# A change to a kernel

A Trainium2 kernel in raw Bass. Each change is traced through the code before it is run; then its result is given, and at the end why.

## The inputs

From the reference program:

~~~python
kernel_name = 'mk_gps_d1_gnn_r8_8db45e'
~~~

The reference program's inputs, by name, type and shape:

~~~text
x: float32 [6250, 512]
src: int32 [100000]
dst: int32 [100000]
L0_gnn_W: float32 [512, 512]
L0_gnn_a_src: float32 [512]
L0_gnn_a_dst: float32 [512]
L0_gnn_bias: float32 [512]
L0_mix_Wqkv: float32 [1536, 512]
L0_mix_temperature: float32 [8, 1, 1]
L0_mix_Wproj: float32 [512, 512]
L0_mix_bproj: float32 [512]
L0_ffn_router_w: float32 [512, 8]
L0_ffn_w1: float32 [8, 512, 256]
L0_ffn_b1: float32 [8, 256]
L0_ffn_w2: float32 [8, 256, 512]
L0_ffn_b2: float32 [8, 512]
L0_ffn_gamma: float32 [8, 512]
L0_ffn_beta: float32 [8, 512]
~~~

## The kernel

This version passes the check below. Parts that the changes do not touch are left out, as marked.

~~~python
from contextlib import ExitStack
import numpy as np
import concourse.bass as bass
from concourse import mybir
F32 = mybir.dt.float32
BF16 = mybir.dt.bfloat16
I32 = mybir.dt.int32
U32 = mybir.dt.uint32
ALU = mybir.AluOpType
ACT = mybir.ActivationFunctionType
AX = mybir.AxisListType
ds = bass.ds
P = 128
N, D, E = 6250, 512, 100000
NT = -(-N // P)
NP = NT * P
# ... lines 17 to 22 left out
ET = EP // P
# ... lines 24 to 28 left out
NE, F = 8, 256
FC = F // P
ST = 2 * N // P + NE
assert ST % 2 == 1 and ST + 2 <= P
LN_EPS, FFN_EPS = 1e-5, 1e-6
NO_NODE = 9999
ROWP = ET // 8
RT = ET // ROWP
LT = 8
LC = ET // LT
assert LC % 2 == 0 and NT <= LC and LT * NT <= D
VISIT = 65536 // VT + 1
def const_layout():
    parts = {
        "ident": np.eye(P),
        "iota_row": np.tile(np.arange(P), (P, 1)),
# ... lines 45 to 51 stand in the diff
        "head_of_row": np.kron(np.eye(2 * KC), np.ones((HD, 1))).reshape(KC, P, 2 * KC).transpose(1, 0, 2).reshape(P, -1),
        "rows_of_head": np.pad(np.kron(np.eye(2 * KC), np.ones((1, HD))), ((0, P - 2 * KC), (0, 0))),
        "ones_row": np.ones((P, P)),
        "minus_half": np.full((P, 1), -0.5),
        "ln_eps": np.full((P, 1), LN_EPS),
        "ffn_eps": np.full((P, 1), FFN_EPS),
        "tile_base": np.arange(P)[:, None] * P,
        "edge_tile_id": np.tile(np.arange(ET), (P, 1)),
        "before": np.triu(np.ones((P, P)), 1),
        "real": (np.arange(NT)[None, :] * P + np.arange(P)[:, None] < N) * 1.0,
        "past_end": (np.arange(NT)[None, :] * P + np.arange(P)[:, None] >= N) * float(P * P),
    }
    at, out = {}, 0
    for name, a in parts.items():
        at[name] = (out, out + a.shape[1])
        out += a.shape[1]
    return np.concatenate([parts[n] for n in parts], 1).astype(np.float32), at
def tiles(eng, n=NT, r=2):
    assert n % r == 1
    with eng.Fori(0, n // r) as i:
        for s in range(r):
            yield r * i + s, s, i
    yield n - 1, 0, n // r
def tiles_behind(eng, n=NT):
    yield 0, 0, 0, None
    with eng.Fori(0, n // 2) as i:
        yield 2 * i + 1, 1, i, (2 * i, 0, i)
        yield 2 * i + 2, 0, i + 1, (2 * i + 1, 1, i)
def lagged(eng, n, depth, last=1, r=2):
    at = lambda tau: tuple((tau - k, (tau - k) % r, (tau - k) // r) if 0 <= tau - k < n else None for k in range(depth + 1))
    lo = depth + (n - last - depth) % r
    for tau in range(lo):
        yield at(tau)
    with eng.Fori(0, (n - last - lo) // r) as i:
        for q in range(r):
            yield tuple((r * i + (lo + q - k), (lo + q - k) % r, i + (lo + q - k) // r) for k in range(depth + 1))
    for tau in range(n - last, n + depth):
        yield at(tau)
class Steps:
    def __init__(self, eng, sem, k):
        self.eng, self.sem, self.k, self.base, self.n = eng, sem, k, 0, 0
# ... lines 93 to 96 left out
        self.n += 1
        ins.then_inc(self.sem, 1)
    def settle(self):
        self.eng.wait_ge(self.sem, self.base + self.n)
def gps_layer(nc, a, out):
    _, at = const_layout()
    dram = lambda name, shape, dt=F32: nc.dram_tensor(name, shape, dt).ap()
    h_rows = dram("h_rows", [NP, D])
    src_lo = dram("src_lo", [EP], BF16)
    lo_hi = dram("lo_hi", [2, ET])
# ... lines 107 to 113 stand in the diff
            return whole.enter_context(nc.semaphore(name))
        def sb(scope, name, shape, dt=F32):
            return scope.enter_context(nc.sbuf_tensor(name, shape, dt))
        def psum(scope, name, shape=(P, D), dt=F32):
            return scope.enter_context(nc.psum_tensor(name, list(shape), dt))
        held = {}
        def hold(eng, s, value):
            name = str(eng.engine)
            if name not in held:
                held[name] = sem(f"held_{len(held)}")
            eng.wait_ge(s, value)
            eng.sem_inc(held[name], 1)
        cst = sb(whole, "cst", list(a["consts"].shape))
        C = {n: cst[:, lo:hi] for n, (lo, hi) in at.items()}
# ... lines 128 to 130 left out
        qT = sb(graph, "qT", [P, KC, NP])
        src_col = sb(graph, "src_col", [P, ET], I32)
# ... lines 133 to 137 left out
        ranges = sb(graph, "ranges", [1, NT * 4], I32)
        w_self = sb(graph, "w_self", [P, NT])
        with ExitStack() as sc:
# ... lines 141 to 153 left out
            dst_i = sb(ps, "dst_i", [P, ET], I32)
            lin_i = sb(ps, "lin_i", [ROWP, EP // ROWP], I32)
# ... lines 156 to 166 left out
            with ps:
# ... lines 168 to 170 left out
                with nc.Block() as block:
# ... lines 172 to 192 left out
                    def _(pe):
# ... lines 194 to 200 left out
                        nc.tensor.matmul(off_ps[0:NT, 0:1], C["before"][0:NT, 0:NT], rout[:, 1:2],
                                         start=True, stop=True).then_inc(tri, 1)
                    @block.vector
                    def _(dve):
# ... lines 205 to 219 left out
                        base = C["tile_base"][0:NT, :]
                        cid = C["edge_tile_id"][0:NT, :]
                        step.done(nc.vector.tensor_scalar(rtmp[:], lohi_bc[:, 0, :], base, float(P - 1),
                                                          ALU.subtract, ALU.is_le))
                        step.settle()
                        step.done(nc.vector.scalar_tensor_tensor(rtmp[:], lohi_bc[:, 1, :], base, rtmp[:],
                                                                 ALU.is_ge, ALU.mult))
                        step.settle()
                        step.done(nc.vector.scalar_tensor_tensor(lohi_bc[:, 0, :], rtmp[:], -1000.0, cid,
                                                                 ALU.mult, ALU.add))
                        step.done(nc.vector.scalar_tensor_tensor(lohi_bc[:, 1, :], cid, 1.0, rtmp[:],
                                                                 ALU.add, ALU.mult))
# ... lines 232 to 235 left out
                        step.done(nc.vector.tensor_scalar(rout[:, 0:1], rout[:, 0:1], 1000.0, float(ET - 2 * VT),
                                                          ALU.add, ALU.min))
                        step.settle()
                        step.done(nc.vector.scalar_tensor_tensor(rout[:, 1:2], rout[:, 1:2], float(VT - 1), rout[:, 0:1],
                                                                 ALU.add, ALU.subtract))
                        step.settle()
                        step.done(nc.vector.tensor_scalar(rout[:, 1:2], rout[:, 1:2], 1.0 / VT, 0.5 / VT - 0.5, ALU.mult, ALU.add))
# ... lines 243 to 251 left out
                        step.done(nc.vector.scalar_tensor_tensor(rout[:, 2:3], off_ps[0:NT, 0:1], float(VT), rout[:, 0:1],
                                                                 ALU.mult, ALU.subtract))
                        step.done(nc.vector.scalar_tensor_tensor(rout[:, 3:4], rout[:, 1:2], float(VT), rout[:, 0:1],
                                                                 ALU.mult, ALU.add))
                        step.settle()
                        step.done(nc.vector.tensor_scalar(rout[:, 1:2], rout[:, 3:4], float(1 - VT), None, ALU.add))
# ... lines 258 to 261 left out
            with pj:
# ... lines 263 to 268 left out
                with ExitStack() as nm:
# ... lines 270 to 276 left out
                    with nc.Block() as block:
# ... lines 278 to 284 left out
                        def _(pool):
                            for t, s, i in tiles(pool, NT, XR):
                                pool.wait_ge(mv_ready, t + 1)
                                pool.wait_ge(ln_kept, t + 1)
                                nc.gpsimd.tensor_tensor(sd[s][:, 0:1], mv[s][:, 1:2], C["ln_eps"], ALU.add).then_inc(rstd_ready, 1)
                                pool.wait_ge(rstd_ready, 2 * t + 1)
                                nc.gpsimd.tensor_tensor(sd[s][:, 1:2], sd[s][:, 0:1], C["minus_half"], ALU.pow).then_inc(rstd_ready, 1)
                        @block.vector
                        def _(dve):
                            dve.sem_inc(ln_kept, XR)
                            dve.sem_inc(T_done, XR)
                            for now, back in lagged(dve, NT, 1, 1, XR):
# ... lines 297 to 303 left out
                                if back:
                                    t, s, i = back
# ... lines 306 to 308 left out
                                    nc.vector.tensor_scalar(xn[s][:], xb[s][:], mv[s][:, 0:1], sd[s][:, 1:2],
                                                            ALU.subtract, ALU.mult).then_inc(xn_ready, 1)
                                    nc.vector.tensor_scalar(ln_keep[:, ds(t, 1), 0], sd[s][:, 1:2], 1.0, None, ALU.add)
                                    nc.vector.scalar_tensor_tensor(ln_keep[:, ds(t, 1), 1], mv[s][:, 0:1], -1.0, sd[s][:, 1:2],
                                                                   ALU.mult, ALU.mult).then_inc(ln_kept, 1)
                        @block.tensor
                        def _(pe):
                            pe.sem_inc(e_kept, XR)
                            for now, back in lagged(pe, NT, 1, 1, XR):
                                if now:
# ... lines 319 to 321 left out
                                    for c in range(KC):
                                        last = nc.tensor.transpose(T_ps[s][:, c * P:(c + 1) * P], xn[s][:, c * P:(c + 1) * P], C["ident"])
                                    last.then_inc(T_done, 1)
                                if back:
                                    t, s, i = back
# ... lines 327 to 332 left out
                        def _(act):
                            act.sem_inc(xnT_ready, XR)
                            act.sem_inc(e_done, 2)
                            for now, back in lagged(act, NT, 1, 1, XR):
                                if now:
                                    t, s, i = now
                                    act.wait_ge(T_done, t + 1 + XR)
                                    act.wait_ge(xnT_kept, t - 1) if not isinstance(t, int) or t > 1 else None
# ... lines 341 to 344 left out
                                if back:
                                    t, s, i = back
# ... lines 347 to 367 left out
                with nc.Block() as block:
                    def rounds(eng):
                        with eng.Fori(0, NT // 2) as i:
                            for s in (0, 1):
                                yield 2 * i + s, s, i, True
                        for j in range(NT - 1, LC // 2):
                            yield j, j % 2, j // 2, j < NT
                    @block.sync
                    def _(sp):
# ... lines 377 to 383 left out
                        for j, s, i, has_node in rounds(sp):
                            if not isinstance(j, int) or j < LC // 2 - 2:
# ... lines 386 to 395 left out
                    def _(pool):
                        pool.wait_ge(low_step, 2)
                        nc.gpsimd.partition_all_reduce(lows[:, 0:1], lows[:, 1:2], P, bass.bass_isa.ReduceOp.max).then_inc(low_step, 1)
                        for j, s, i, has_node in rounds(pool):
                            if not isinstance(j, int) or j > 0:
                                pool.wait_ge(rows_done, 2 * j - 1 + 2)
                            hold(pool, lo_in[2 * s], 16 * i + 16)
                            nc.gpsimd.tensor_scalar(hot[0][:], lo_row[2 * s][:], C["iota_col"], None, ALU.is_equal).then_inc(hot_ready, 1)
                    @block.scalar
                    def _(act):
# ... lines 406 to 410 left out
                        for j, s, i, has_node in rounds(act):
                            act.wait_ge(rows_done, 2 * j + 2)
                            act.wait_ge(lo_in[2 * s + 1], 16 * i + 16)
                            nc.scalar.activation(hot[1][:], lo_row[2 * s + 1][:], ACT.Abs, bias=C["minus_col"]).then_inc(apart, 1)
                            if not isinstance(j, int) or j < NT - 1:
                                fetch(j + 1, 1 - s)
                            act.wait_ge(apart, j + 1)
                            nc.scalar.activation(hot[1][:], hot[1][:], ACT.Relu, bias=C["ones"], scale=-1.0).then_inc(hot_odd, 1)
# ... lines 419 to 440 left out
                    def _(dve):
# ... lines 442 to 444 left out
                        steps = Steps(dve, split, 0)
                        def step(ins):
                            steps.done(ins)
                            steps.settle()
# ... lines 449 to 455 left out
                        nc.vector.tensor_scalar(lows[:, 1:2], lows[:, 0:1], -1.0, None, ALU.mult).then_inc(low_step, 1)
                        dve.wait_ge(g_in, 16)
                        def masks(c, b):
                            cols = hi_col[:, ds(c * LT, LT)].unsqueeze(2).broadcast_to([P, LT, NT])
                            hold(dve, cols_ready, c + 1)
                            nc.vector.tensor_tensor(mask[b][:], cols, C["iota_row"][:, 0:NT].unsqueeze(1).broadcast_to([P, LT, NT]),
                                                    ALU.is_equal).then_inc(mask_ready, 1)
                        def picks(c, b):
                            dve.wait_ge(mask_ready, c + 1)
                            dve.wait_ge(rows_done, c + 3)
                            nc.vector.tensor_tensor(prod[b][:], mask[b][:], row_ps[b][:, 0:LT * NT].rearrange("p (j n) -> p j n", n=NT), ALU.mult).then_inc(rows_free, 1)
# ... lines 467 to 485 left out
                with nc.Block() as block:
                    @block.gpsimd
                    def _(pool):
                        for one in front_sems:
                            pool.sem_clear(one)
            def load_ranges(eng, t, n):
                _, found = nc.values_load_multi_w_load_instructions(ranges[:, ds(4 * t, 4 * n - 1)], [eng.engine], min_val=-ET, max_val=NT * ET,
# ... lines 493 to 495 left out
            def visit_ranges(eng):
                second = []
                def of(t):
                    if second:
                        return second.pop()
                    both = load_ranges(eng, t, 1 if isinstance(t, int) else 2)
# ... lines 502 to 506 left out
            with ExitStack() as pk:
# ... lines 508 to 532 left out
                with nc.Block() as block:
# ... lines 534 to 553 left out
                    def _(pool):
# ... lines 555 to 559 left out
                        for t, s, i in tiles(pool):
# ... lines 561 to 564 left out
                            nc.gpsimd.tensor_scalar(rest[s][:], rest[s][:], ln_now[:, 0:1], ln_now[:, 1:2], ALU.mult, ALU.add).then_inc(rest_step, 1)
# ... lines 566 to 572 left out
                    def _(dve):
# ... lines 574 to 578 left out
                        for t, s, i in tiles(dve):
# ... lines 580 to 582 left out
                            nc.vector.tensor_scalar(window[:], C["iota_row"], C["tile_start"][:, ds(t, 1)], None, ALU.add).then_inc(win_ready, 1)
# ... lines 584 to 607 left out
                        steps = Steps(dve, fin, 0)
                        steps.n = 1
                        def step(ins):
                            steps.done(ins)
                            steps.settle()
# ... lines 613 to 626 left out
                    def _(act):
# ... lines 628 to 632 left out
                        for one in (kb_ready, vb_ready, q_ready):
                            act.sem_inc(one, 2)
# ... lines 635 to 652 left out
                    def _(pe):
# ... lines 654 to 691 left out
                        nc.tensor.transpose(pq_ps[0:NT, P:2 * P], pq[:, 1, :], C["ident"]).then_inc(pq_ready, 1)
            with ExitStack() as fo:
# ... lines 694 to 698 left out
                with nc.Block() as block:
# ... lines 700 to 703 left out
                    def _(dve):
                        for c in range(KC):
                            nc.vector.scalar_tensor_tensor(abT[:, c, :], kv_ps[:, c * P:(c + 1) * P], temp[:, c:c + 1],
                                                           C["same_head"], ALU.mult, ALU.mult).then_inc(fold_dve, 1)
# ... lines 708 to 721 left out
        with ExitStack() as ag:
# ... lines 723 to 756 left out
            with nc.Block() as block:
                @block.sync
                def _(sp):
# ... lines 760 to 766 left out
                    for now, back, _, _, back4, _, back6 in lagged(sp, NT, 6):
                        if back:
                            t, s, i = back
# ... lines 770 to 777 left out
                        if back6:
                            t, s, i = back6
                            sp.wait_ge(xf_ready, t + 3)
                            sp.dma_start(xf_rows[ds(t * P, P), 0:D], xf[s][:]).then_inc(xf_out[s], 16)
                        if now:
                            t, s, i = now
                            first, limit, shift = range_of(t)
                            if not isinstance(t, int) or 0 < t < NT - 1:
# ... lines 786 to 797 left out
                def _(pool):
                    range_of = visit_ranges(pool)
                    for now, _, _, back3 in lagged(pool, NT, 3):
# ... lines 801 to 810 left out
                        if back3:
# ... lines 812 to 814 left out
                            nc.gpsimd.tensor_tensor(sd[s][:, 0:1], mv[s][:, 1:2], C["ln_eps"], ALU.add).then_inc(var_ready, 1)
                            pool.wait_ge(var_ready, t + 1)
                            nc.gpsimd.tensor_tensor(sd[s][:, 1:2], sd[s][:, 0:1], C["minus_half"], ALU.pow).then_inc(rstd_ready, 1)
                @block.scalar
                def _(act):
# ... lines 820 to 827 left out
                    for now, _, back2, _, back4, back5, back6 in lagged(act, NT, 6, 3):
                        if now:
# ... lines 830 to 848 left out
                            if not isinstance(t, int) or t < NT - 2:
# ... lines 850 to 875 left out
                def _(pe):
# ... lines 877 to 886 left out
                    def turn(t):
                        pe.wait_ge(cap_ready, t + 2)
                        hold(pe, inv_ready, t + 1)
                        nc.tensor.transpose(den_ps[:, P:P + NH], capped[:], C["ident"][0:NH, 0:NH]).then_inc(turned, 1)
                    def spread(t, s):
                        pe.wait_ge(wide_ready, t + 2)
                        pe.wait_ge(qd_ready, t + 1)
                        for c in range(KC):
                            last = nc.tensor.transpose(spread_ps[:, c * P:(c + 1) * P], wide[s][:, c * P:(c + 1) * P], C["ident"])
                        last.then_inc(spread_done, 1)
                    def total(t):
                        pe.wait_ge(total_ready, t + 1)
                        pe.wait_ge(rs_step, 2 * t + 1)
                        nc.tensor.matmul(s_ps[:, 0:1], w_total[:], C["ones"], start=True, stop=True).then_inc(s_done, 1)
                    def visit(v, s, opens):
                        for j in range(VT):
                            pe.wait_ge(w_ready, VT * v + j + 1)
                            pe.wait_ge(row_in[j], 16 * v + 16)
                            nc.tensor.matmul(acc_ps[s][:], W[:, j, :], G[j][:], start=(opens and j == 0), stop=(j == VT - 1),
# ... lines 906 to 911 left out
                    for now, back, _, _, back4, back5 in lagged(pe, NT, 5, 4):
# ... lines 913 to 917 left out
                        if back:
                            total(back[0])
                        if now:
                            t, s, i = now
                            if not isinstance(t, int) or t < NT - 1:
                                spread(t + 1, 1 - s)
                            if not isinstance(t, int) or t < NT - 3:
                                turn(t + 3)
                            if not isinstance(t, int) or t < NT - 4:
# ... lines 927 to 943 left out
                        if back4:
# ... lines 945 to 947 left out
                            for c in range(KC):
                                last = nc.tensor.transpose(T_ps[:, c * P:(c + 1) * P], xf[s][:, c * P:(c + 1) * P], C["ident"])
                            last.then_inc(T_done, 1)
                @block.vector
                def _(dve):
# ... lines 953 to 972 left out
                    for one in (x2_out, xf_out):
                        for s in (0, 1):
                            dve.sem_inc(one[s], 16)
# ... lines 976 to 979 left out
                    def inverses(t):
                        dve.wait_ge(turned, t + 2)
                        dve.wait_ge(den_done, min(t + 2, NT) if isinstance(t, int) else t + 2)
                        hold(dve, wide_ready, t + 1)
                        nc.vector.reciprocal(den[:], den_ps[:, P:P + NH]).then_inc(inv_ready, 1)
                    def scaled_q(t, s):
                        hold(dve, spread_done, t + 3)
                        hold(dve, y_done, t + 1)
                        nc.vector.tensor_tensor(qd[s][:], qT[:, :, ds(t * P, P)], spread_ps[:].rearrange("p (c k) -> p c k", c=KC), ALU.mult).then_inc(qd_ready, 1)
                    def visit(v, at_tile, opens):
# ... lines 990 to 992 left out
                        for j in range(VT):
# ... lines 994 to 997 left out
                            nc.vector.scalar_tensor_tensor(W[:, j, :], window[:], dst_col[:, ds(at_tile + j, 1)], e_top[:, half, j % HT, :],
                                                           ALU.is_equal, ALU.min).then_inc(w_ready, 1)
                        hold(dve, w_ready, VT * v + VT)
                        if opens:
# ... lines 1002 to 1010 left out
                    for now, back, back2, back3 in lagged(dve, NT, 3, 3):
                        if now:
                            t, s, i = now
                            first, limit, shift = range_of(t)
                            nc.vector.tensor_scalar(window[:], C["iota_row"], C["tile_start"][:, ds(t, 1)], None, ALU.add).then_inc(window_ready, 1)
# ... lines 1016 to 1018 left out
                            if not isinstance(t, int) or t < NT - 2:
                                inverses(t + 2)
                            if not isinstance(t, int) or t < NT - 3:
                                caps(t + 3)
                        if back:
                            t, s, i = back
# ... lines 1025 to 1035 left out
                        if back:
                            t, s, i = back
# ... lines 1038 to 1044 left out
                        if back:
                            t, s, i = back
# ... lines 1047 to 1053 left out
                        if back:
                            t, s, i = back
                            dve.wait_ge(rs_step, 2 * t + 3)
                            nc.vector.scalar_tensor_tensor(mixed[s][:], own[s][:], w_self[:, ds(t, 1)], acc_ps[s][:], ALU.mult, ALU.add).then_inc(mixed_ready, 1)
# ... lines 1058 to 1070 left out
                        if back3:
# ... lines 1072 to 1074 left out
                            nc.vector.scalar_tensor_tensor(nm[s][:], mv[s][:, 0:1], -1.0, sd[s][:, 1:2], ALU.mult, ALU.mult).then_inc(nm_ready, 1)
        graph.close()
        with ExitStack() as ex:
            w1 = sb(ex, "w1", [P, NE, KC, F])
            w2 = sb(ex, "w2", [P, NE, FC, D])
            b1 = sb(ex, "b1", [P, NE, FC])
            b2_part = sb(ex, "b2_part", [3, NE, D], BF16)
            ones16 = sb(ex, "ones16", [P, P], BF16)
            gamma = sb(ex, "gamma", [P, NE, D])
            beta = sb(ex, "beta", [P, NE, D])
            token_of = sb(ex, "token_of", [P, P], I32)
# ... lines 1086 to 1091 stand in the diff
                rest, spare = sb(ro, "rest", [P, NT, NE]), sb(ro, "spare", [P, NT, NE])
                pick = sb(ro, "pick", [P, 2, NT, NE])
                picked_by = sb(ro, "picked_by", [P, NT, NE])
                run = [sb(ro, f"run{s}", [P, NT, NE]) for s in (0, 1)]
                end = [sb(ro, f"end{s}", [P, NE]) for s in (0, 1)]
                filled, filled_i = sb(ro, "filled", [P, NE]), sb(ro, "filled_i", [P, NE], I32)
                start = sb(ro, "start_of", [P, NE])
                slot_f, listed_i, part_i = sb(ro, "slot_f", [P, 2, NT]), sb(ro, "listed_i", [P, 2, NT], I32), sb(ro, "part_i", [P, 2, NT], I32)
# ... lines 1100 to 1105 stand in the diff
                named = [sb(ro, f"named{b}", [P, 2, QT, 2, ST], BF16) for b in (0, 1)]
                gates = sb(ro, "gates", [P, 2, NT])
                weight = sb(ro, "weight", [P, NT, NE])
                nobody = sb(ro, "nobody", [P, D + NE])
                b2_nat, b2_left = sb(ro, "b2_nat", [P, NE * D // P]), sb(ro, "b2_left", [P, 2, NE * D // P])
                b2_piece = [sb(ro, f"b2_piece{k}", [P, NE * D // P], BF16) for k in range(3)]
                b2_in, b2_cut = sem("r_b2_in"), sem("r_b2_cut")
                unlisted, token_f = sb(ro, "unlisted", [P, P]), sb(ro, "token_f", [P, P])
                ahead_ps, count_ps, token_ps = psum(ro, "ahead_ps"), psum(ro, "count_ps"), psum(ro, "token_ps")
                weight_ready, nobody_ready, kept = sem("r_weight_ready"), sem("r_nobody_ready"), sem("r_kept")
                r_step, dif_ready, exp_ready, picks_ready, picks_counted, lo_ready, hi_ready, row_named, tile_named, hot_used = (
                    sem("r_" + n) for n in ("step", "dif_ready", "exp_ready", "picks_ready", "picks_counted", "lo_ready", "hi_ready", "row_named",
                                            "tile_named", "hot_used"))
                with nc.Block() as block:
                    @block.sync
# ... lines 1121 to 1136 stand in the diff
                        nc.gpsimd.memset(ones16[:], 1.0)
                        for dst, src in ((w1[:], a["w1"]), (w2[:], a["w2"]), (b1[:], a["b1"]),
                                         (gamma[:], a["gamma"].partition_broadcast(P)), (beta[:], a["beta"].partition_broadcast(P))):
                            nc.gpsimd.dma_start(dst, src).then_inc(weights_in, 16)
                        for c in range(NT // QT):
                            b = c % 2
                            pool.wait_ge(hi_ready, c + 1)
                            if c >= 2:
                                pool.wait_ge(hot_used, c - 1)
                            for k in (0, 1):
                                last = nc.gpsimd.tensor_scalar(named[b][:, k, :, 0, :], hot_hi[b][:, k], C["row_no"], None, ALU.mult)
                            last.then_inc(row_named, 1)
                    @block.scalar
                    def _(act):
                        act.wait_ge(dif_ready, 1)
                        nc.scalar.activation(dif[:, 1, :], dif[:, 0, :], ACT.Exp).then_inc(exp_ready, 1)
                        for c in range(NT // QT):
# ... lines 1154 to 1157 left out
                            for j in range(QT):
                                last = nc.scalar.activation(named[b][:, :, j, 1, :], hot_hi[b][:, :, j, :], ACT.Copy, scale=float(c * QT + j))
                            last.then_inc(tile_named, 1)
                    @block.tensor
                    def _(pe):
                        flat = lambda v: v.rearrange("p t e -> p (t e)")
                        pe.wait_ge(picks_ready, 1)
                        nc.tensor.matmul(ahead_ps[:, 0:NT * NE], C["before"], flat(picked_by[:]), start=True, stop=True)
                        nc.tensor.matmul(count_ps[:, 0:NT * NE], C["ones_row"], flat(picked_by[:]), start=True, stop=True).then_inc(picks_counted, 1)
                        for c in range(NT // QT):
# ... lines 1168 to 1171 left out
                            for k in (0, 1):
                                for j in range(QT):
                                    last = nc.tensor.matmul(token_ps[:, 0:2 * ST], hot_lo[b][:, k, j, :], named[b][:, k, j].rearrange("p o s -> p (o s)"),
# ... lines 1175 to 1177 left out
                    def _(dve):
                        steps = Steps(dve, r_step, 0)
                        def step(ins):
                            steps.done(ins)
                            steps.settle()
# ... lines 1183 to 1185 left out
                        step(V.tensor_copy(iota16[:], C["iota_row"]))
                        expert_id = every_tile(C["iota_row"][:, 0:NE])
                        for k, left in ((0, logits), (1, rest)):
                            step(V.tensor_reduce(top[:, k, :], left[:], AX.X, ALU.max))
                            step(V.tensor_tensor(spare[:], left[:], every_expert(top[:, k, :]), ALU.is_equal))
                            step(V.scalar_tensor_tensor(spare[:], spare[:], -100.0, expert_id, ALU.mult, ALU.add))
                            step(V.tensor_reduce(first[:], spare[:], AX.X, ALU.min))
                            step(V.tensor_scalar(first[:], first[:], 100.0, None, ALU.add))
                            step(V.tensor_tensor(pick[:, k], expert_id, every_expert(first[:]), ALU.is_equal))
                            if k == 0:
                                step(V.scalar_tensor_tensor(rest[:], pick[:, 0], -3e38, logits[:], ALU.mult, ALU.add))
                        V.tensor_tensor(dif[:, 0, :], top[:, 1, :], top[:, 0, :], ALU.subtract).then_inc(dif_ready, 1)
                        for k in (0, 1):
                            step(V.tensor_tensor(pick[:, k], pick[:, k], every_expert(C["real"]), ALU.mult))
# ... lines 1200 to 1213 left out
                        step(V.tensor_tensor(gates[:, 1, :], dif[:, 1, :], gates[:, 0, :], ALU.mult))
                        V.tensor_tensor(spare[:], pick[:, 0], every_expert(gates[:, 0, :]), ALU.mult)
                        step(V.tensor_tensor(weight[:], pick[:, 1], every_expert(gates[:, 1, :]), ALU.mult))
# ... lines 1217 to 1225 left out
                        step(V.tensor_scalar(filled[:], upto[:, NT - 1, :], float(P - 1), None, ALU.add))
# ... lines 1227 to 1239 left out
                        step(V.scalar_tensor_tensor(other[:], every_tile(start[:]), float(P), other[:], ALU.mult, ALU.add))
                        for k in (0, 1):
                            step(V.tensor_tensor(spare[:], pick[:, k], other[:], ALU.mult))
                            step(V.tensor_reduce(slot_f[:, k, :], spare[:], AX.X, ALU.add))
                        step(V.tensor_tensor(slot_f[:], slot_f[:], C["past_end"].unsqueeze(1).broadcast_to([P, 2, NT]), ALU.add))
# ... lines 1245 to 1249 left out
                        for c in range(NT // QT):
# ... lines 1251 to 1255 left out
                            for hot, of, w, ready in ((hot_hi, hi, ST, hi_ready), (hot_lo, lo, P, lo_ready)):
                                for k in (0, 1):
                                    last = V.tensor_tensor(hot[b][:, k], iota16[:, 0:w].unsqueeze(1).broadcast_to([P, QT, w]),
                                                           of[:, k, c * QT:(c + 1) * QT].unsqueeze(2).broadcast_to([P, QT, w]), ALU.is_equal)
                                last.then_inc(ready, 1)
                        flat = owner[:].rearrange("o g k -> o (g k)")
                        step(V.tensor_scalar(filled[:], ends[:], 4.0, None, ALU.add))
                        step(V.tensor_tensor(at_or_past[:], C["iota_row"][0:1, 0:packs * PK].unsqueeze(2).broadcast_to([1, packs * PK, NE]),
                                             filled[0:1, :].unsqueeze(1).broadcast_to([1, packs * PK, NE]), ALU.is_ge))
                        step(V.tensor_reduce(flat, at_or_past[:], AX.X, ALU.add))
                        step(V.tensor_scalar(flat, flat, float(NE - 1), None, ALU.min))
                        step(V.tensor_copy(packed[:], owner[:, :, 0]))
# ... lines 1268 to 1275 stand in the diff
            with ExitStack() as ep:
                ring = lambda n, name, shape, dt=F32: [sb(ep, f"{name}{s}", shape, dt) for s in range(n)]
                R8 = 8
                rows, gate = ring(R8, "xs", [P, D + NE]), ring(R8, "gate", [P, 2])
                IG = R8 // 2
                idx_get, idx_add = ring(2, "idx_get", [P, IG], I32), ring(2, "idx_add", [P, IG], I32)
                w1_now, rowsT, hidT = ring(2, "w1_now", [P, KC, F]), ring(2, "xsT", [P, KC, P]), ring(2, "hidT", [P, FC, P])
                z, zn, y = ring(2, "z", [P, D]), ring(2, "zn", [P, D]), ring(2, "y", [P, D])
                zbn, zmv, zsd, zrn = ring(2, "zbn", [P, 6]), ring(2, "zmv", [P, 2]), ring(2, "zsd", [P, 2]), ring(2, "zrn", [P, 2])
                T_ps, hid_ps, o_ps = ([psum(ep, f"{n}{s}") for s in (0, 1)] for n in ("xT_ps", "hid_ps", "o_ps"))
                rows_in = [sem(f"xs_in{s}") for s in range(R8)]
                get_in, add_in, y_out = ([sem(f"{n}{s}") for s in (0, 1)] for n in ("get_in", "add_in", "y_out"))
# ... lines 1288 to 1290 left out
                     "zvar_ready", "zsd_ready", "zrn_ready", "zn_ready", "zg_ready", "y_ready"))
                def with_experts(eng, steps):
                    assert (ST - 1) % R8 == 0 and R8 == PK
                    found = None
                    for n, lags in enumerate(steps):
                        k = next(k for k, one in enumerate(lags) if one)
                        tau = lags[k][0] + k
                        if n % PK == 0:
                            j = tau // PK if isinstance(tau, int) else lags[k][2] + (lags[k][1] + k) // PK
                            _, found = nc.values_load_multi_w_load_instructions(expert_pack[:, ds(j, 2)], [eng.engine], min_val=0, max_val=NE ** PK - 1)
                        def expert(back, at=n % PK + 4, both=found):
# ... lines 1302 to 1307 stand in the diff
                    @block.sync
                    def _(sp):
                        for now, _, back2, *_ in lagged(sp, -(-ST // IG), 4):
                            if now:
                                g, s, i = now
                                if not isinstance(g, int) or g >= 2:
                                    for b in range(s * IG, s * IG + IG):
                                        hold(sp, rows_in[b], 16 * i)
                                n = min(IG, ST - g * IG) if isinstance(g, int) else IG
                                sp.dma_start(idx_get[s][:, 0:n], token_of[:, ds(g * IG, n)]).then_inc(get_in[s], 16)
                            if back2:
                                g, s, i = back2
                                if not isinstance(g, int) or g >= 2:
                                    hold(sp, y_out[1], g * (8 * IG) - 8 * IG)
                                n = min(IG, ST - g * IG) if isinstance(g, int) else IG
                                sp.dma_start(idx_add[s][:, 0:n], token_of[:, ds(g * IG, n)]).then_inc(add_in[s], 16)
# ... lines 1324 to 1330 stand in the diff
                                pool.wait_ge(zmv_ready, t + 1)
                                pool.wait_ge(zrn_ready, t + 1)
                                nc.gpsimd.tensor_tensor(zsd[s][:, 0:1], zmv[s][:, 1:2], C["ffn_eps"], ALU.add).then_inc(zvar_ready, 1)
                                pool.wait_ge(zvar_ready, t + 1)
                                nc.gpsimd.tensor_tensor(zsd[s][:, 1:2], zsd[s][:, 0:1], C["minus_half"], ALU.pow).then_inc(zsd_ready, 1)
# ... lines 1336 to 1342 stand in the diff
                                hold(pool, y_ready, t + 3)
                                nc.gpsimd.indirect_dma_start(out, bass.IndirectOffsetOnAxis(ap=idx_add[b // IG][:, b % IG:b % IG + 1], axis=0), y[s][:], None,
                                                             compute_op=ALU.add).then_inc(y_out[s], 16)
                            if now:
                                t, b, i = now
                                if b % IG == 0:
                                    hold(pool, get_in[b // IG], 16 * i + 16)
                                hold(pool, z0_ready, t + 1)
                                nc.gpsimd.indirect_dma_start(rows[b][:], None, xf_rows, bass.IndirectOffsetOnAxis(ap=idx_get[b // IG][:, b % IG:b % IG + 1], axis=0)).then_inc(rows_in[b], 16)
                        pool.wait_ge(y_out[0], 16 * (ST // 2 + 1))
                        pool.wait_ge(y_out[1], 16 * (ST // 2))
                    @block.tensor
                    def _(pe):
# ... lines 1356 to 1359 left out
                        for expert, (now, back, back2) in with_experts(pe, lagged(pe, ST, 2, 1, R8)):
                            if now:
# ... lines 1362 to 1365 left out
                                for c in range(KC):
                                    last = nc.tensor.transpose(T_ps[s][:, c * P:(c + 1) * P], rows[b][:, c * P:(c + 1) * P], C["ident"])
                                last.then_inc(T_done, 1)
                            if back:
                                t, b, i = back
# ... lines 1371 to 1379 left out
                            if back2:
# ... lines 1381 to 1384 left out
                                pe.wait_ge(z0_ready, t - 1 + R8)
# ... lines 1386 to 1391 left out
                    def _(act):
# ... lines 1393 to 1396 left out
                        for expert, (now, back, _, back3) in with_experts(act, lagged(act, ST, 3, 1, R8)):
# ... lines 1398 to 1403 left out
                            if back:
                                t, b, i = back
# ... lines 1406 to 1424 left out
                    def _(dve):
                        dve.wait_ge(weights_in, 16 * 5)
                        dve.sem_inc(z0_ready, R8)
# ... lines 1428 to 1430 left out
                        for expert, (_, _, back2, back3, back4) in with_experts(dve, lagged(dve, ST, 4, 1, R8)):
                            if back2:
# ... lines 1433 to 1438 left out
                                nc.vector.tensor_scalar(gate[b][:, 1:2], rows[b][:, ds(new + D, 1)], -1.0, None, ALU.mult)
                                nc.vector.tensor_tensor(z[s][:], o_ps[s][:], rows[b][:, 0:D], ALU.add).then_inc(z0_ready, 1)
                            if back3:
# ... lines 1442 to 1445 left out
                                nc.vector.tensor_tensor(zrn[s][:, 0:1], zsd[s][:, 1:2], gate[b][:, 0:1], ALU.mult)
                                nc.vector.scalar_tensor_tensor(zrn[s][:, 1:2], zmv[s][:, 0:1], zsd[s][:, 1:2], gate[b][:, 1:2],
                                                               ALU.mult, ALU.mult).then_inc(zrn_ready, 1)
                            if back4:
# ... lines 1450 to 1453 left out
                                nc.vector.tensor_tensor(zn[s][:], zn[s][:], of(gamma, old), ALU.mult).then_inc(zg_ready, 1)
                            if back4:
                                t, b, i = back4
                                s, i2 = halves(b, i)
                                hold(dve, zg_ready, t + 1)
                                if not isinstance(t, int) or t >= 2:
                                    hold(dve, y_out[s], 16 * i2)
                                nc.vector.scalar_tensor_tensor(y[s][:], of(beta, old), gate[b][:, 0:1], zn[s][:], ALU.mult, ALU.add).then_inc(y_ready, 1)
                            if back2:
                                t, b, i = back2
                                s = b % 2
                                hold(dve, z0_ready, t + 1 + R8)
# ... lines 1466 to 1468 left out
def lay_out(inputs):
    f = lambda n: np.asarray(inputs[n])
    pad = lambda v, n, c: np.concatenate([v, np.full((n - v.shape[0],) + v.shape[1:], c, v.dtype)])
    rows = lambda w: np.ascontiguousarray(w.reshape(-1, P, w.shape[-1]).transpose(1, 0, 2))
    src, dst = pad(f("src"), EP, 0), pad(f("dst"), EP, NO_NODE)
    temp = f("L0_mix_temperature").reshape(KC, 2)
    return {
        "consts": const_layout()[0],
        "x": pad(f("x"), NP, 0),
        "src_col": np.ascontiguousarray(src.reshape(ET, P).T), "dst_col": np.ascontiguousarray(dst.reshape(ET, P).T),
        "src_lin": src.reshape(ROWP, -1), "dst_lin": dst.reshape(ROWP, -1),
        "wg": rows(f("L0_gnn_W").T), "w_nat": rows(f("L0_gnn_W")),
        "avec": rows(np.stack([f("L0_gnn_a_src"), f("L0_gnn_a_dst")], 1)),
        "gbias": f("L0_gnn_bias"), "pbias": f("L0_mix_bproj"),
        "wqkv": rows(f("L0_mix_Wqkv").T), "wproj": rows(f("L0_mix_Wproj").T),
        "temp": np.ascontiguousarray(np.repeat(temp, 64, axis=1).T),
        "router": rows(f("L0_ffn_router_w")),
        "w1": np.ascontiguousarray(f("L0_ffn_w1").reshape(NE, KC, P, F).transpose(2, 0, 1, 3)),
        "w2": np.ascontiguousarray(f("L0_ffn_w2").reshape(NE, FC, P, D).transpose(2, 0, 1, 3)),
        "b1": np.ascontiguousarray(f("L0_ffn_b1").reshape(NE, FC, P).transpose(2, 0, 1)),
        "b2": f("L0_ffn_b2"), "gamma": f("L0_ffn_gamma"), "beta": f("L0_ffn_beta"),
    }
def kernel(**inputs):
    import concourse.bacc as _bacc
    from concourse.bass_utils import run_bass_kernel_spmd as _run
# ... lines 1494 to 1499 stand in the diff
~~~

## The check

Each version is built for the chip and then run in the instruction-level simulator with its race detector on. The run must end, and the outputs must be finite and agree with the reference within bounds. A version can fail by a data race, a semaphore race, a deadlock, NaN or inf, wrong values, a read of memory that it has not written, or a refusal by the build. The simulator fills memory that was never written with NaN and refuses most reads of bytes that still belong to an earlier tile.

## Change 1, to the kernel above

~~~diff
--- before.py
+++ after.py
@@ -45,7 +45,7 @@
         "iota_col": np.arange(P)[:, None],
         "minus_col": -np.arange(P)[:, None],
         "row_no": np.arange(P)[:, None] + 1,
-        "nobody": NP + np.arange(P)[:, None] + 1,
+        "nobody": NP + np.arange(P)[:, None] + 1 + P * (np.arange(P)[None, :] % 2),
         "tile_start": np.tile(np.arange(NT) * P, (P, 1)),
         "same_head": np.kron(np.eye(2), np.ones((64, 64))),
         "ones": np.ones((P, 1)),
@@ -107,7 +107,7 @@
     ranges_d = dram("ranges_d", [NT, 4], I32)
     pq_rows = dram("pq_rows", [2, NP])
     res_rows = dram("res_rows", [NP, D])
-    xf_rows = dram("xf_rows", [NP + P, D + NE])
+    xf_rows = dram("xf_rows", [NP + 2 * P, D + NE])
     b2_split = dram("b2_split", [3, NE * D], BF16)
     with ExitStack() as whole:
         def sem(name):
@@ -1086,6 +1086,7 @@
             PK = 8
             packs = -(-(ST + 4) // PK) + 1
             expert_pack = sb(ex, "expert_pack", [1, packs], I32)
+            opens_pack = sb(ex, "opens_pack", [1, packs], I32)
             weights_in = sem("expert_weights_in")
             with ExitStack() as ro:
                 top, first, dif = sb(ro, "top_logit", [P, 2, NT]), sb(ro, "first", [P, NT]), sb(ro, "dif", [P, 2, NT])
@@ -1100,6 +1101,7 @@
                 hi, lo = sb(ro, "slot_hi", [P, 2, NT], BF16), sb(ro, "slot_lo", [P, 2, NT], BF16)
                 iota16 = sb(ro, "iota16", [P, P], BF16)
                 at_or_past, owner, packed = sb(ro, "at_or_past", [1, packs * PK, NE]), sb(ro, "owner", [1, packs, PK]), sb(ro, "packed", [1, packs])
+                opens, opens_f = sb(ro, "opens", [1, packs, PK]), sb(ro, "opens_f", [1, packs])
                 QT = 7
                 assert NT % QT == 0 and NT < P
                 hot_lo, hot_hi = ([sb(ro, f"{n}{b}", [P, 2, QT, w], BF16) for b in (0, 1)] for n, w in (("hot_lo", P), ("hot_hi", ST)))
@@ -1121,16 +1123,17 @@
                     def _(sp):
                         sp.dma_start(b2_nat[:], a["b2"].rearrange("e (q c) -> (e q) c", c=NE * D // P)).then_inc(b2_in, 16)
                         sp.wait_ge(nobody_ready, 1)
-                        sp.dma_start(xf_rows[NP:NP + P, :], nobody[:]).then_inc(kept, 16)
-                        sp.dma_start(out[NP:NP + P, :], nobody[:, 0:D]).then_inc(kept, 16)
+                        for b in (NP, NP + P):
+                            sp.dma_start(xf_rows[b:b + P, :], nobody[:]).then_inc(kept, 16)
+                            sp.dma_start(out[b:b + P, :], nobody[:, 0:D]).then_inc(kept, 16)
                         sp.wait_ge(weight_ready, 1)
                         sp.dma_start(xf_rows[0:NP, D:D + NE].rearrange("(t p) e -> p t e", p=P), weight[:]).then_inc(kept, 16)
                         for k in range(3):
                             sp.wait_ge(b2_cut, 2 * k + 1)
                             sp.dma_start(b2_split[k, :].rearrange("(p c) -> p c", p=P), b2_piece[k][:]).then_inc(kept, 16)
-                        sp.wait_ge(kept, 96)
+                        sp.wait_ge(kept, 128)
                         sp.dma_start(b2_part[:].rearrange("k e d -> k (e d)"), b2_split).then_inc(kept, 16)
-                        sp.wait_ge(kept, 112)
+                        sp.wait_ge(kept, 144)
                     @block.gpsimd
                     def _(pool):
                         nc.gpsimd.memset(nobody[:], 0.0).then_inc(nobody_ready, 1)
@@ -1268,8 +1271,14 @@
                         for k in range(1, PK):
                             step(V.scalar_tensor_tensor(packed[:], owner[:, :, k], float(NE ** k), packed[:], ALU.mult, ALU.add))
                         step(V.tensor_copy(expert_pack[:], packed[:]))
+                        step(V.tensor_copy(opens[:], owner[:]))
+                        step(V.tensor_tensor(opens[:].rearrange("o g k -> o (g k)")[:, 1:], flat[:, 1:], flat[:, 0:packs * PK - 1], ALU.is_gt))
+                        step(V.tensor_copy(opens_f[:], opens[:, :, 0]))
+                        for k in range(1, PK):
+                            step(V.scalar_tensor_tensor(opens_f[:], opens[:, :, k], float(2 ** k), opens_f[:], ALU.mult, ALU.add))
+                        step(V.tensor_copy(opens_pack[:], opens_f[:]))
                         dve.wait_ge(hot_used, NT // QT)
-                        step(V.tensor_scalar(unlisted[:, 0:ST], token_ps[:, 0:ST], 0.0, C["nobody"], ALU.is_equal, ALU.mult))
+                        step(V.scalar_tensor_tensor(unlisted[:, 0:ST], token_ps[:, 0:ST], 0.0, C["nobody"][:, 0:ST], ALU.is_equal, ALU.mult))
                         step(V.scalar_tensor_tensor(token_f[:, 0:ST], token_ps[:, 0:ST], -1.0, unlisted[:, 0:ST], ALU.add, ALU.add))
                         step(V.scalar_tensor_tensor(token_f[:, 0:ST], token_ps[:, ST:2 * ST], float(P), token_f[:, 0:ST], ALU.mult, ALU.add))
                         step(V.tensor_copy(token_of[:, 0:ST], token_f[:, 0:ST]))
@@ -1302,6 +1311,18 @@
                             one = both[(at - back) // PK] >> (at - back) % PK * (NE.bit_length() - 1)
                             return nc.s_assert_within(one & (NE - 1), 0, NE - 1)
                         yield expert, lags
+                def with_openings(eng, steps):
+                    found = None
+                    for n, lags in enumerate(steps):
+                        k = next(k for k, one in enumerate(lags) if one)
+                        tau = lags[k][0] + k
+                        if n % PK == 0:
+                            j = tau // PK if isinstance(tau, int) else lags[k][2] + (lags[k][1] + k) // PK
+                            if not isinstance(j, int) or j > 0:
+                                _, found = nc.values_load_multi_w_load_instructions(opens_pack[:, ds(j - 1, 2)], [eng.engine], min_val=0, max_val=2 ** PK - 1)
+                        def opens_expert(back, at=n % PK + 4 + PK, both=found):
+                            return (both[(at - back) // PK] >> (at - back) % PK) & 1
+                        yield opens_expert, lags
                 def halves(s, i):
                     return s % 2, R8 // 2 * i + s // 2
                 with nc.Block() as block:
@@ -1324,7 +1345,7 @@
                     @block.gpsimd
                     def _(pool):
                         pool.wait_ge(weights_in, 16 * 5)
-                        for now, _, _, _, _, _, _, _, back8, _, back10 in lagged(pool, ST, 10, 1, R8):
+                        for opens_expert, (now, _, _, _, _, _, _, _, back8, _, back10) in with_openings(pool, lagged(pool, ST, 10, 1, R8)):
                             if back8:
                                 t, b, i = back8
                                 s = b % 2
@@ -1336,7 +1357,9 @@
                             if back10:
                                 t, b, i = back10
                                 s, i2 = halves(b, i)
-                                if not isinstance(t, int) or t > 0:
+                                if not isinstance(t, int) or t >= 4:
+                                    hold(pool, y_out[1 - s], (opens_expert(10) + (i2 + s - 1)) * 16)
+                                elif t > 0:
                                     hold(pool, y_out[1 - s], 16 * i2 + 16 * s)
                                 if b % IG == 0:
                                     hold(pool, add_in[b // IG], 16 * i + 16)
@@ -1494,6 +1517,6 @@
     nc = _bacc.Bacc("TRN2", target_bir_lowering=False, num_devices=1)
     arrays = {f"in_{n}": v for n, v in lay_out(inputs).items()}
     a = {n[3:]: nc.dram_tensor(n, v.shape, mybir.dt.from_np(v.dtype), kind="ExternalInput").ap() for n, v in arrays.items()}
-    out = nc.dram_tensor("out", (NP + P, D), F32, kind="ExternalOutput").ap()
+    out = nc.dram_tensor("out", (NP + 2 * P, D), F32, kind="ExternalOutput").ap()
     gps_layer(nc, a, out)
     return _run(nc, [arrays], core_ids=[0]).results[0]["out"][:N]
~~~

### Trace

1. Hunks in order.
- `"nobody"` grows from [P,1] to [P,P], adding P on odd columns.
- `xf_rows` gains P rows.
- `opens_pack` [1,packs] I32 is added, and `opens`, `opens_f` inside `ro`.
- Sync writes two padding slabs in `xf_rows` and `out`; the `kept` waits become 128 and 144.
- Vector computes opening bits and packs them; `unlisted` becomes a `scalar_tensor_tensor`.
- `with_openings` loads `opens_pack` on the Pool engine.
- The scatter's wait on `y_out[1 - s]` becomes data dependent from tile 4.
- `out` gains P rows.

2. Constants. N=6250, so NT=49, NP=6272, ST=97+8=105. With PK=8, packs=ceil(109/8)+1=15, and packs*PK=120. The constant growth is 127 columns, 508 bytes per partition; the new tiles are 60, 480 and 60 bytes. No total can be formed from the printed lines.

3. Padding ids. An empty slot gives 0 - 1 + NP + p + 1 + 128*(slot%2), that is 6272..6399 for even slots and 6400..6527 for odd ones. The arrays end at 6528, so nothing is out of bounds. `for b in (NP, NP + P)` initialises both slabs of both arrays from the zeroed `nobody`. The operand `C["nobody"][:, 0:ST]` is [128,105] in SBUF beside one PSUM input, which suits VectorE: the PSUM limit is one tensor input.

4. `kept`. Four slab writes, one weight write and three splits are 8*16=128; the reload brings 144. Both waits take the full total, so no intermediate count is relied on.

5. Opening bits. `flat` at index t+4 is the owner of tile t, since `filled` is `ends` + 4. `opens[1:]` is `flat[:, 1:]` is_gt `flat[:, 0:119]`, both length 119. Index 0 keeps `owner`, which is 0 because 0 >= end+4 is false. Skipped empty experts still give a rise. The packed sum is at most 255, exact in fp32. Each step settles before the next, so the copies into `opens` and the overwrite are ordered.

6. Does `with_openings` pick the right bit? `lagged(pool, 105, 10, 1, 8)` has lo=10+94%8=16; the prologue is tau 0..15, the loop 88/8=11 trips, the tail tau 104..114. All three begin at multiples of 8, so n%8 equals tau%8. Position wanted is tau-6 = 8(j-1)+(tau%8+2); the code uses at-10 = n%8+2, in 2..9, over two words at j-1. At tau 14: j=1, bit 8, word 1 bit 0, flat 8, tile 4. Middle, i=5, q=3: tau 59, j=7, words 6 and 7, bit 5, flat 53, tile 49. At tau 114: j=14, words 13 and 14, bit 4, flat 108, tile 104. All agree, and 14 is below 15. Tau 0..7 loads nothing, and no back10 exists there.

7. Wait values. Tile t=2*i2+s. The old value 16*(i2+s) is tile t-1's completion. The new one gives the same with the bit at 1 and tile t-3's with the bit at 0. For t=20, i2=10, s=0: 160 means tile 19; 144 means tile 17. For t=21: 176 means tile 20; 160 means tile 18. So neighbouring scatters of one expert may now be in flight together.

8. Can two live scatters touch the same row of `out`? The Trainium skill's DMA page warns that an accumulate reads its destination and writes it later, so an intervening write is lost. Tiles t and t-2: vector waits `y_out[s]` at 16*i2, which is t-2's completion, before writing `y[s]`, and Pool waits `y_ready`; that pair is ordered. Tiles t and t-1 in one expert hold different tokens, as a token's two choices are different experts. Their empty slots are in different slabs by parity. A change of expert sets the bit. Trailing tiles of owner 7 hold only padding, again alternating. By actual rows, they are disjoint.

9. Who else relied on the serial chain? Sync reloads `idx_add[s]` after only `hold(sp, y_out[1], g * (8 * IG) - 8 * IG)`, that is 32g-32. Its former users are tiles 4g-8..4g-5, and 32g-32 is the completion of tile 4g-5. Formerly 4g-5 could not issue before 4g-6 completed, so one semaphore covered all four. For g=4: the wait is 96, tile 11 done. Tile 11 with bit 0 waited `y_out[0]` >= 80, tile 8 only. Tile 10, which takes its offsets from column 2 of `idx_add[0]`, signals `y_out[0]` 96, and nothing before the reload waits for that.

10. Is tile 10 covered by another route? Vector's wait for `y_out[0]` 96 is before y(12), later than tile 11's scatter. Sync's wait on `rows_in` for group g (gathers 16..19) reaches back, on Pool, to scatters up to tile 9 at tau 19. The `z0_ready` wait for gather 19 needs z0 of tile 11, at vector step 13, after y(8) only. None covers tile 10's completion.

11. Could queue order close it? Pool issues tile 10 before tile 11, and software descriptors come from Q7 cores, so the offsets are probably consumed in order. The skill's DMA page also states that each increment lands only after earlier writes of that SDMA engine, with all 16 engines posting under SWDGE. Yet the same page says two DMAs on one engine are not ordered and that the completion semaphore is the ordering an author has. The sibling buffer `idx_get` waits for all four `rows_in` before its reload. For a detector following semaphores, the reload of `idx_add` against tile 10's offset read is unordered, and this recurs in most groups, since about thirteen tiles share an expert.

12. Remaining places. The final waits take both parities, 53*16 and 52*16. Increments to one `y_out` never overlap, as t-2 completes before t is issued, so those waits are unambiguous. `opens_pack` is written in the preceding block.

13. Weighing. Values and bounds hold up. The one order removed without replacement is scatter 4g-6 before the reload of `idx_add`; descriptor order may hide it on the machine, and a detector that places the offset read at issue would let it pass. The first failure to expect is a data race on `idx_add`, met from about group 2 or 3, with concurrent accumulates on `out` a second candidate if the detector takes whole extents.

Verdict before the run: it fails with a data race (chance of passing: 45 in 100).

### Result

The version passed the check. It also gave the right result on a Trainium2 chip.

## Why change 1 passed

A near version failed with a data race:

~~~text
RaceCondition: Single-core race (core 0)
READ(out) without proper synchronization with prior op WRITE(out) that updates y_out1 to 816, but this READ only waited on y_out1 >= 800. Both are SDMA packets (numbered per (queue, engine) ring, over the whole run, in the order their producers registered them): prior is packet #1165 on SWDGE queue 0 (qPoolDynamic) engine 6; current is packet #1166 on SWDGE queue 0 (qPoolDynamic) engine 6: same ring (engine 6), but no packet from #1165 up to (not including) #1166 carries DMB, and a bit on the later packet itself orders nothing before it. Remedy: DMB on the earlier packet (or one between them)  [cut]
[cut]
~~~

From that version to this one (the hunks that bear on the fault; one other is left out):

~~~diff
--- before.py
+++ after.py
@@ -46,5 +46,5 @@
         "minus_col": -np.arange(P)[:, None],
         "row_no": np.arange(P)[:, None] + 1,
-        "nobody": NP + np.arange(P)[:, None] + 1,
+        "nobody": NP + np.arange(P)[:, None] + 1 + P * (np.arange(P)[None, :] % 2),
         "tile_start": np.tile(np.arange(NT) * P, (P, 1)),
         "same_head": np.kron(np.eye(2), np.ones((64, 64))),
@@ -108,5 +108,5 @@
     pq_rows = dram("pq_rows", [2, NP])
     res_rows = dram("res_rows", [NP, D])
-    xf_rows = dram("xf_rows", [NP + P, D + NE])
+    xf_rows = dram("xf_rows", [NP + 2 * P, D + NE])
     b2_split = dram("b2_split", [3, NE * D], BF16)
     with ExitStack() as whole:
@@ -1124,6 +1124,7 @@
                         sp.dma_start(b2_nat[:], a["b2"].rearrange("e (q c) -> (e q) c", c=NE * D // P)).then_inc(b2_in, 16)
                         sp.wait_ge(nobody_ready, 1)
-                        sp.dma_start(xf_rows[NP:NP + P, :], nobody[:]).then_inc(kept, 16)
-                        sp.dma_start(out[NP:NP + P, :], nobody[:, 0:D]).then_inc(kept, 16)
+                        for b in (NP, NP + P):
+                            sp.dma_start(xf_rows[b:b + P, :], nobody[:]).then_inc(kept, 16)
+                            sp.dma_start(out[b:b + P, :], nobody[:, 0:D]).then_inc(kept, 16)
                         sp.wait_ge(weight_ready, 1)
                         sp.dma_start(xf_rows[0:NP, D:D + NE].rearrange("(t p) e -> p t e", p=P), weight[:]).then_inc(kept, 16)
@@ -1278,5 +1279,5 @@
                         step(V.tensor_copy(opens_pack[:], opens_f[:]))
                         dve.wait_ge(hot_used, NT // QT)
-                        step(V.tensor_scalar(unlisted[:, 0:ST], token_ps[:, 0:ST], 0.0, C["nobody"], ALU.is_equal, ALU.mult))
+                        step(V.scalar_tensor_tensor(unlisted[:, 0:ST], token_ps[:, 0:ST], 0.0, C["nobody"][:, 0:ST], ALU.is_equal, ALU.mult))
                         step(V.scalar_tensor_tensor(token_f[:, 0:ST], token_ps[:, 0:ST], -1.0, unlisted[:, 0:ST], ALU.add, ALU.add))
                         step(V.scalar_tensor_tensor(token_f[:, 0:ST], token_ps[:, ST:2 * ST], float(P), token_f[:, 0:ST], ALU.mult, ALU.add))
@@ -1517,5 +1518,5 @@
     arrays = {f"in_{n}": v for n, v in lay_out(inputs).items()}
     a = {n[3:]: nc.dram_tensor(n, v.shape, mybir.dt.from_np(v.dtype), kind="ExternalInput").ap() for n, v in arrays.items()}
-    out = nc.dram_tensor("out", (NP + P, D), F32, kind="ExternalOutput").ap()
+    out = nc.dram_tensor("out", (NP + 2 * P, D), F32, kind="ExternalOutput").ap()
     gps_layer(nc, a, out)
     return _run(nc, [arrays], core_ids=[0]).results[0]["out"][:N]
~~~

The easiest place to break was two scatters into `out` in flight together. With the opening bit at 0, tile t=2*i2+s waits for `(opens_expert(10) + (i2 + s - 1)) * 16`, the completion of tile t-3, so t-1 may still be running. Real rows are disjoint between tiles of one expert; empty slots are not unless something separates them.

The near version gave every tile the ids `NP + np.arange(P)[:, None] + 1`, so adjacent tiles at the end of the list, with padding on the same partitions and no opening between them, named the same rows. Its message fits exactly: 816 is the 51st odd tile, 101; a wait of 800 is that of tile 102 (i2=51, s=0). Likely that pair. One ring did not order them, as the DMA page also says.

Here `P * (np.arange(P)[None, :] % 2)` and `C["nobody"][:, 0:ST]` send neighbours to different slabs, and `out` with `NP + 2 * P` rows holds both. Tiles t-2 and t share a slab, but Vector's `hold(dve, y_out[s], 16 * i2)` precedes `y[s]` and its `y_ready`. A change of expert sets the bit. Before the change, each scatter waited for its predecessor.

The rule, accumulates into the same rows need a completion wait, is on the DMA page and in the message.

The trace in hindsight. Steps 11 and 13 went wrong. Step 9 is right that nothing waits for `y_out[0]` 96, tile 10's own signal, before the reload of `idx_add`, but the buffer holds offsets, not the data being added. What must end before a reload is the offset read. Step 11 had the likely answer: both scatters are issued in order from Pool, whose Q7 cores build the descriptors, so completion of tile 4g-5 follows Pool's reading of 4g-6's offsets. Step 11 then applied a warning about data written by two DMAs to this read. The pass shows the checker accepts the order; how it places the read is not printed, and the chip result alone does not prove that order.

Step 13's "group 2" is also false: tile 3 keeps the old wait, `16 * i2 + 16 * s` = 32, which is tile 2. Its second candidate, whole extents of `out`, did not occur either: step 8 had closed the real risk by rows, and the pass shows that the checker did not fault disjoint rows.

To carry over. When a wait between accumulating indirect DMAs is relaxed, check the destination rows of every pair left in flight, padding slots and all-padding tiles included. Before an offset buffer is reloaded, check which completion wait covers each DMA that reads it; here the wait for tile 4g-5's completion was accepted for tile 4g-6 too.
